# A change to a kernel

A Trainium2 kernel in raw Bass. Each change is traced through the code before it is run; then its result is given, and at the end why.

## The inputs

From the reference program:

~~~python
kernel_name = 'mk_gnn_ffn_d2_gnn_r8_13be2c'
~~~

The reference program's inputs, by name, type and shape:

~~~text
x: float32 [2500, 1024]
src: int32 [40000]
dst: int32 [40000]
edge_weight: float32 [40000]
L0_gnn_W: float32 [1024, 1024]
L0_ffn_ln1_g: float32 [1024]
L0_ffn_ln1_b: float32 [1024]
L0_ffn_w1: float32 [512, 1024]
L0_ffn_b1: float32 [512]
L0_ffn_ln2_g: float32 [512]
L0_ffn_ln2_b: float32 [512]
L0_ffn_w2: float32 [1024, 512]
L0_ffn_b2: float32 [1024]
L1_gnn_W: float32 [4, 1024, 256]
L1_gnn_a_l: float32 [4, 256]
L1_gnn_a_r: float32 [4, 256]
L1_ffn_router_w: float32 [1024, 8]
L1_ffn_router_b: float32 [8]
L1_ffn_sw1: float32 [1024, 256]
L1_ffn_sb1: float32 [256]
L1_ffn_sw2: float32 [256, 1024]
L1_ffn_sb2: float32 [1024]
L1_ffn_rw1: float32 [8, 1024, 256]
L1_ffn_rb1: float32 [8, 256]
L1_ffn_rw2: float32 [8, 256, 1024]
L1_ffn_rb2: float32 [8, 1024]
~~~

## The kernel

This version passes the check below. Parts that the changes do not touch are left out, as marked.

~~~python
from contextlib import ExitStack
import concourse.bass as bass
from concourse import mybir
F32 = mybir.dt.float32
F32R = mybir.dt.float32r
BF16 = mybir.dt.bfloat16
I32 = mybir.dt.int32
U32 = mybir.dt.uint32
ALU = mybir.AluOpType
ACT = mybir.ActivationFunctionType
AX = mybir.AxisListType
P = 128
N_NODES = 2500
N_EDGES = 40000
D = 1024
KD = D // P
HALF = 512
EPS = 1e-5
NT = -(-N_NODES // P)
LAST = N_NODES - (NT - 1) * P
NPAD = NT * P
EP, EC = 125, 320
GT = 2
NG = (N_EDGES + NT * (GT * P - 1)) // (GT * P)
NE = NG * GT
# ... lines 26 to 28 left out
HEADS = 4
# ... lines 30 to 33 left out
NATIVE = 3
AHEAD = 4
EXPERTS = 8
EH = 256
TOPK = 2
NPAIR = NT * TOPK
PG = (N_NODES * TOPK + EXPERTS * (GT * P - 1)) // (GT * P)
PG += PG % 2
PT = PG * GT
# ... lines 43 to 47 left out
SPLIT_BEFORE = {max(0, at - 7): b for b, at in enumerate(BATCH_AT)}
TURN_BEFORE = {max(0, at - 5): b for b, at in enumerate(BATCH_AT)}
COPY_BEFORE = {max(0, at - 4): b for b, at in enumerate(BATCH_AT)}
# ... lines 51 to 59 left out
RING = 6
# ... lines 61 to 65 left out
    __getattr__ = dict.__getitem__
class Steps:
    def __init__(self, eng, sem):
        self.eng, self.sem, self.n = eng, sem, 0
    def done(self, ins):
        ins.then_inc(self.sem, 1)
        self.n = self.n + 1
    def link(self, ins):
        self.done(ins)
        self.eng.wait_ge(self.sem, self.n)
def at_least(eng, sem, value):
    if not isinstance(value, int) or value > 0:
        eng.wait_ge(sem, value)
class Item:
    def __init__(self, j, unroll, off):
        self.j, self.unroll, self.off = j, unroll, off
        self.i = j * unroll + off
    def buf(self, count):
# ... lines 84 to 90 stand in the diff
        def item(lag):
            if (first and b < lag) or (last and b >= lag):
                return None
            return Item(j, unroll, b - lag)
        body(item, b)
    for j in range(lead):
        for b in range(unroll):
            step(j, b, j == 0, False)
# ... lines 99 to 109 stand in the diff
        step(turns, b, False, True)
class Alloc:
    def __init__(self, nc, ctx):
        self.nc, self.ctx, self.sems = nc, ctx, []
        ctx.callback(self.end)
    def end(self):
        if self.sems:
            self.nc.clear_and_free_semaphores(self.sems)
            self.nc.all_engine_barrier()
    def sb(self, name, shape, dt=F32):
        return self.ctx.enter_context(self.nc.sbuf_tensor(name, shape, dt))
    def psum(self, name, shape, dt=F32):
        return self.ctx.enter_context(self.nc.psum_tensor(name, shape, dt))
    def sem(self, name):
        self.sems.append(self.nc.alloc_semaphore(name))
        return self.sems[-1]
def split_products(pe, out, lefts, rights, chunks, start=True, stop=True):
    for k in range(chunks):
        (lh, ll), (rh, rl) = lefts(k), rights(k)
        for n, (x, y) in enumerate(((lh, rh), (lh, rl), (ll, rh))):
            mm = pe.matmul(out, x, y, start=start and k == 0 and n == 0, stop=stop and k == chunks - 1 and n == 2)
    return mm
def stage_sort_and_project(nc, g):
    with ExitStack() as ctx:
        a = Alloc(nc, ctx)
        sb, sem = a.sb, a.sem
# ... lines 136 to 146 left out
        iota_g, iota_c, iota_r = sb("iota_g", [P, NG]), sb("iota_c", [P, NE]), sb("iota_r", [P, P])
# ... lines 148 to 151 left out
        ranked, of_group = sb("ranked", [P, 2, EC], I32), sb("of_group", [P, NG])
# ... lines 153 to 170 left out
        turned, z = a.psum("z0_turned", [P, 2, HALF]), a.psum("z0_z", [P, 2, HALF])
        counts, placed = a.psum("edge_counts", [P, HALF]), a.psum("placed", [P, 3, HALF])
# ... lines 173 to 179 left out
        (w_high, w_low, zeros_ready, lists_clear, pool_ready, iotas_ready, rows_ready, merge_used, in_row_ready, counted, v_done, x_in,
         pads_ready, abs_ready, sums_ready, quant_ready, quant_turned, quant_kept, to_row_ready, apart_ready,
         to_col_ready, placed_used) = (sem(n) for n in (
             "w_high w_low zeros_ready lists_clear pool_ready iotas_ready rows_ready merge_used in_row_ready counted v_done x_all_in "
             "x_pads_ready abs_ready sums_ready quant_ready quant_turned quant_kept to_row_ready apart_ready "
# ... lines 185 to 199 left out
        def _(sp):
            rows = lambda t: t.rearrange("(p c) -> p c", p=EP)
            sp.dma_start(dst_i[e, :], rows(g.dst)).then_inc(dst_in, 16)
            sp.dma_start(src_in[e, :], rows(g.src_in)).then_inc(edges_in, 16)
            sp.dma_start(w_in[e, :], rows(g.edge_weight)).then_inc(edges_in, 16)
# ... lines 205 to 210 left out
            def load_tile(n):
                count = LAST if n == NT - 1 else P
                at_least(sp, xn_ready, n - 1)
                sp.dma_start(x_ring[0:count, n % 2, :], g.x[n * P:n * P + count, :]).then_inc(x_ring_in[n % 2], 16)
# ... lines 215 to 249 left out
        def _(pool):
# ... lines 251 to 267 left out
            q.iota(iota_g[:], pattern=[[GT * P, NG]], base=0, channel_multiplier=0, **small).then_inc(iotas_ready, 1)
            pool.wait_ge(lists_clear, 16 * LISTS)
            pool.wait_ge(rows_ready, 1)
            for c in range(SCATTERED):
                k = c % LISTS
                at_least(pool, scattered[k], c // LISTS * 16)
                pool.indirect_dma_start(
                    out=g.lists[k], out_offset=bass.IndirectOffsetOnAxis(ap=row_i[0:EP, c:c + 1], axis=0),
                    in_=payload[0:EP, c, :], in_offset=None).then_inc(scattered[k], 16)
# ... lines 277 to 279 left out
        def _(pe):
# ... lines 281 to 297 left out
            def place_columns(columns):
                for j in columns:
                    pe.wait_ge(to_row_ready, j + 1)
                    pe.wait_ge(to_col_ready, j + 1)
                    for k, (bank, first, last) in enumerate(((0, True, True), (1, True, True), (2, True, False), (2, False, True))):
                        mm = t.matmul(placed[:, bank, 0:NE], to_row[e, j % RING, k, :], to_col[e, j % RING, :],
                                      start=j == 0 and first, stop=j == PLACED - 1 and last)
                    mm.then_inc(placed_used, 1)
# ... lines 306 to 334 left out
        def _(act):
# ... lines 336 to 338 left out
            def root(n):
                k = n % 2
                act.wait_ge(mv_ready, n + 1)
                s_.activation(std[:, k:k + 1], mv[:, k, 1:2], ACT.Sqrt, bias=g.eps[:, 0:1]).then_inc(std_ready, 1)
            for k in range(KD // 2):
                act.wait_ge(w_raw_in[k], 16)
                s_.copy(w_hi[:, 2 * k:2 * k + 2, :], w_raw[:, 2 * k:2 * k + 2, :]).then_inc(w_high, 1)
                if k == 1:
                    root(0)
            def apart(j):
                at_least(act, to_col_ready, j - 1)
                s_.activation(col_apart[e, j % 2, :], iota_c[e, :], ACT.Square, bias=minus_col[e, j:j + 1]).then_inc(apart_ready, 1)
            def to_columns(columns):
                for j in columns:
# ... lines 353 to 358 left out
                    act.wait_ge(apart_ready, j + 1)
                    at_least(act, placed_used, j - RING + 1)
                    s_.activation(to_col[e, j % RING, :], col_apart[e, j % 2, :], ACT.Relu, bias=ones_f[e, 0:1],
                                  scale=-1.0).then_inc(to_col_ready, 1)
            for s in range(SORT_STEPS):
                n = tile_of(s, 3)
                if n is not None:
                    act.wait_ge(z_ready, 2 * n + 2)
                    s_.copy(zout[:, n % 2, HALF:D], z[:, 1, :]).then_inc(z_copied, 1)
                n = tile_of(s, 1)
                if n is not None:
                    act.wait_ge(turned_ready, n + 1)
                    at_least(act, z_ready, 2 * (n - 1))
                    s_.copy(hi[:, n % 2].rearrange("p k n -> p (k n)"), turned[:].rearrange("p h n -> p (h n)")).then_inc(hi_ready, 1)
# ... lines 373 to 375 left out
                if n is not None:
# ... lines 377 to 380 left out
                    s_.activation(xn[:, k, :], x_ring[:, k, :], ACT.Identity, bias=nmr[:, k:k + 1],
                                  scale=rstd[:, k:k + 1]).then_inc(xn_ready, 1)
# ... lines 383 to 387 left out
                if n is not None:
                    act.wait_ge(z_ready, 2 * n + 1)
                    at_least(act, stored[n % 2], n // 2 * 16)
                    s_.copy(zout[:, n % 2, 0:HALF], z[:, 0, :]).then_inc(z_copied, 1)
                to_columns(columns[len(columns) // 2:])
                for m in quant_in(s):
                    act.wait_ge(quant_turned, m + 1)
                    if m < 4:
                        out = g.t1[:, :, m * P:(m + 1) * P]
                        src = turned[:].rearrange("p h (c n) -> p (h c) n", n=P)
                    else:
                        out = g.t2[:, :, (m - 4) * 2 * P:(m - 3) * 2 * P].rearrange("p c (a n) -> p a c n", a=2)
                        src = turned[:].rearrange("p a (c n) -> p a c n", n=P)
                    s_.copy(out, src).then_inc(quant_kept, 1)
        @block.vector
        def _(dve):
# ... lines 404 to 472 left out
            def to_rows(columns):
                for j in columns:
                    at_least(dve, placed_used, j - RING + 1)
                    v.scalar_tensor_tensor(out=to_row[e, j % RING], in0=iota_r[e].unsqueeze(1).to_broadcast([EP, 4, P]),
                                           scalar=at_row[e, j:j + 1],
                                           in1=held[e, j, :].unsqueeze(2).to_broadcast([EP, 4, P]),
                                           op0=ALU.is_equal, op1=ALU.mult).then_inc(to_row_ready, 1)
            def arrived(n):
                dve.wait_ge(raw_in[n % 2], 16 * (n // 2 + 1))
            def absolute_sum(m):
# ... lines 483 to 485 left out
                if m == 7:
                    dve.wait_ge(raw_used, SUMS + 8)
                    v.tensor_reduce(abs_all[:], abs_sum[:], AX.X, ALU.add).then_inc(abs_ready, 1)
# ... lines 489 to 573 left out
def gather_groups(nc, pool, r, g, table):
    for i in range(NG):
        at_least(pool, r.multiplied, i - 3)
        for q in range(GT):
            slot = i % 4 * GT + q
            pool.indirect_dma_start(
                out=r.rows[:, slot, :], out_offset=None, in_=table,
                in_offset=bass.IndirectOffsetOnAxis(ap=g.src[:, i * GT + q:i * GT + q + 1], axis=0),
            ).then_inc(r.gathered[slot], 16)
# ... lines 583 to 588 left out
            **{s: a.sem(f"g0_{s}") for s in ("multiplied", "pace")})
        share = a.sb("g0_share", [P, 4, P])
        goes = a.sb("g0_goes", [P, 4, P], F32R)
# ... lines 592 to 663 left out
def stage_first_ffn(nc, g):
    with ExitStack() as ctx:
        a = Alloc(nc, ctx)
        sb = lambda n, s, dt=F32: a.sb(f"f0_{n}", s, dt)
# ... lines 668 to 678 left out
        rows = sb("rows", [P, 2, D])
# ... lines 680 to 730 left out
        def _(pe):
# ... lines 732 to 748 left out
            for s in range(STEPS):
# ... lines 750 to 782 left out
                if n is not None:
# ... lines 784 to 792 left out
                    mm.then_inc(h2_ready, 1)
        @block.scalar
        def _(act):
            s_ = nc.scalar
            s_.copy(t1[:].rearrange("p c n -> p (c n)"), g.t1[:].rearrange("p c n -> p (c n)")).then_inc(t1_ready, 1)
# ... lines 798 to 804 left out
            for s in range(STEPS):
                if s <= 3:
                    high(s)
                for k, (first, end, at) in enumerate(FIRST_NORM):
                    if at == s:
                        act.wait_ge(mv_ready, end)
                        s_.activation(std[:, first:end], mv[:, first:end, 1], ACT.Sqrt, bias=eps_eps[:, 0:1],
                                      scale=1.0 + EPS).then_inc(std_ready, 1)
                for k, (first, end, at) in enumerate(SECOND_NORM):
                    if at == s:
                        act.wait_ge(mv2_ready, end)
                        s_.activation(std2[:, first:end], mv2[:, first:end, 1], ACT.Sqrt,
                                      bias=g.eps[:, 0:1]).then_inc(std2_ready, 1)
                n = tile_of(s, 0)
                if n is not None:
                    act.wait_ge(rstd_ready, 1 + max(k for k in range(len(FIRST_NORM)) if FIRST_NORM[k][0] <= n))
                    at_least(act, turned_ready, n - 1)
                    s_.activation(rows[:, n % 2, :], g.x_all[:, n, :], ACT.Identity, bias=nmr[:, n:n + 1],
                                  scale=rstd[:, n:n + 1]).then_inc(rows_ready, 1)
# ... lines 824 to 830 left out
                if n is not None:
# ... lines 832 to 835 left out
                    s_.activation(rows2[:, n % 2, :], hidden[:, n, :], ACT.Identity, bias=nmr2[:, n:n + 1],
                                  scale=rstd2[:, n:n + 1]).then_inc(rows2_ready, 1)
                n = tile_of(s, 2, 1)
                if n is not None:
# ... lines 840 to 843 left out
                    s_.copy(hi2[:, n % 2].rearrange("p k n -> p (k n)"), turned[:, n % 2, :]).then_inc(hi2_ready, 1)
# ... lines 845 to 933 left out
    done = Z_FIRST
# ... lines 935 to 938 left out
        done = upto
def stage_attention(nc, g):
    with ExitStack() as ctx:
        a = Alloc(nc, ctx)
        sb = lambda n, s, dt=F32: a.sb(f"t_{n}", s, dt)
# ... lines 944 to 956 left out
        apart = sb("apart", [P, 8, P], F32R)
# ... lines 958 to 964 left out
        PAIRS, SC = NT // GT, 4 * HEADS
# ... lines 966 to 985 left out
        def _(sp):
# ... lines 987 to 989 left out
            for k, (n, count) in enumerate(BLOCKS):
                sp.dma_start(g.place_rows[n:n + count, :], place_turned[0:count, k, :]).then_inc(places_stored, 16)
            sp.wait_ge(scores_done, 1)
            sp.dma_start(g.el.rearrange("(t p) h -> p t h", p=P), g.scores[:, :, 0:HEADS]).then_inc(el_stored, 16)
            for t in range(NT):
                sp.wait_ge(z_kept, 2 * t + 2)
                sp.dma_start(g.z1[t * P:(t + 1) * P, :], zout[:, t % 2, :]).then_inc(stored[t % 2], 16)
# ... lines 997 to 1000 left out
        def _(pool):
            q = nc.gpsimd
            pool.wait_ge(el_stored, 16)
            for n in range(NE):
                at_least(pool, taken, n - EL_LEAD)
                q.indirect_dma_start(
                    out=g.edge_el[:, n, :], out_offset=None, in_=g.el,
                    in_offset=bass.IndirectOffsetOnAxis(ap=g.src[:, n:n + 1], axis=0),
                ).then_inc(el_in[BATCH_OF[n]], 16)
        @block.tensor
        def _(pe):
# ... lines 1012 to 1021 left out
            def score_pair(i):
# ... lines 1023 to 1026 left out
                for c in range(KD):
                    for m, part in enumerate((pair_hi, pair_lo)):
                        mm = t.matmul(masked[0:SC, k, 0:GT * P], g.att[:, c, :], part[:, k, c, :],
                                      start=c == 0 and m == 0, stop=c == KD - 1 and m == 1)
                mm.then_inc(scores_ready, 1)
# ... lines 1032 to 1050 left out
            def z_product(j):
# ... lines 1052 to 1062 left out
                mm = t.matmul(z[:, h, :], left[:, k, c, :], right[:, c, h * HALF:(h + 1) * HALF],
                              start=c == 0 and part == 0, stop=c == KD - 1 and part == 2)
                if (j + 1) % (PRODUCTS // 2) == 0:
                    mm.then_inc(z_ready, 1)
                if j % PRODUCTS == PRODUCTS // 2 and n + 1 < NT:
                    turn_tile(n + 1, NT + n + 1)
            def turn_rows(b):
                pe.wait_ge(parts_ready, b + 1)
# ... lines 1071 to 1075 left out
            def mask_chunk(n):
# ... lines 1077 to 1079 left out
                pe.wait_ge(apart_ready, n + 1)
                at_least(pe, taken, n - 2)
                t.matmul(masked[:, n % 3, :], apart[:, n % 8, :], never[:].rearrange("p h n -> p (h n)"),
# ... lines 1083 to 1096 left out
        def _(act):
            s = nc.scalar
            def high(n, count):
                act.wait_ge(turned_ready, count + 1)
                if count < NT:
                    at_least(act, scores_ready, n // GT - 1)
                    s.copy(pair_hi[:, n // GT % 2, :, n % GT * P:(n % GT + 1) * P],
                           bank_of(count)[:].rearrange("p h (c n) -> p (h c) n", n=P)).then_inc(hi_ready, 1)
                else:
                    at_least(act, z_ready, 2 * (n - 1))
                    s.copy(hi[:, n % 2].rearrange("p k n -> p (k n)"),
                           bank_of(count)[:].rearrange("p h n -> p (h n)")).then_inc(hi_ready, 1)
            def normed(n):
                s.activation(g.x_all[:, n, :], g.x_all[:, n, :], ACT.Identity, bias=nmr[:, n:n + 1],
                             scale=rstd[:, n:n + 1]).then_inc(xn_odd, 1)
            s.activation(std[:], g.node_mv[:, :, 1], ACT.Sqrt, bias=g.eps[:, 0:1]).then_inc(std_ready, 1)
# ... lines 1113 to 1120 left out
            for k in range(KD // 2):
# ... lines 1122 to 1124 left out
                s.copy(w_hi[:, 2 * k:2 * k + 2, :], w_raw[:, 2 * k:2 * k + 2, :]).then_inc(w_high, 1)
            def keep(j):
# ... lines 1127 to 1129 left out
                s.copy(zout[:, n % 2, h * HALF:(h + 1) * HALF], z[:, h, :]).then_inc(z_kept, 1)
            def set_apart(n):
                at_least(act, masked_ready, n - 7)
                s.activation(apart[:, n % 8, :], g.iota1[:], ACT.Square,
                             bias=minus_place[:, n:n + 1]).then_inc(apart_ready, 1)
            def rows(b):
                act.wait_ge(rows_turned, b + 1)
                at_least(act, masked_ready, BATCH_AT[b - 1] if b else 0)
                s.copy(el_rows[0:2 * BATCH, b % 2, :], row_bank[0:2 * BATCH, :]).then_inc(rows_ready, 1)
            act.wait_ge(pick_ready, 1)
            ahead = 5
            for n, products in attention_turns():
# ... lines 1142 to 1144 left out
                else:
                    if n in COPY_BEFORE:
                        rows(COPY_BEFORE[n])
# ... lines 1148 to 1155 left out
        def _(dve):
            v = nc.vector
            st = Steps(dve, v_done)
            def low(n, count):
                dve.wait_ge(hi_ready, count + 1)
                if count < NT:
                    tokens = slice(n % GT * P, (n % GT + 1) * P)
                    at_least(dve, scores_ready, n // GT - 1)
                    v.tensor_tensor(pair_lo[:, n // GT % 2, :, tokens], bank_of(count)[:].rearrange("p h (c n) -> p (h c) n", n=P),
                                    pair_hi[:, n // GT % 2, :, tokens].bitcast(F32), ALU.subtract).then_inc(lo_ready, 1)
                    return
                v.tensor_tensor(lo[:, n % 2].rearrange("p k n -> p (k n)"), bank_of(count)[:].rearrange("p h n -> p (h n)"),
# ... lines 1168 to 1182 left out
            for k, (n, count) in enumerate(BLOCKS):
                v.tensor_copy(place_turned[0:count, k, :], row_bank[0:count, k * P:(k + 1) * P]).then_inc(places_kept, 1)
# ... lines 1185 to 1213 left out
            def parts(b):
# ... lines 1215 to 1218 left out
                edges = g.edge_el[:, chunks, :]
                whole = edges.rearrange("p n h -> p h n")
                st.link(v.tensor_scalar(far[:, 0:size], g.place[:, chunks], 0.0, -FAR, ALU.is_equal, ALU.mult))
                st.link(v.tensor_tensor(edges, edges, far[:, 0:size].unsqueeze(2).to_broadcast([P, size, HEADS]), ALU.add))
                st.link(v.tensor_copy(el_parts[:, b % 2, :, 0, 0:size], whole))
                v.tensor_tensor(el_parts[:, b % 2, :, 1, 0:size], whole, el_parts[:, b % 2, :, 0, 0:size].bitcast(F32),
                                ALU.subtract).then_inc(parts_ready, 1)
            def take(n):
                dve.wait_ge(masked_ready, n + 1)
                q = n % GT
                v.tensor_reduce(largest[:, q, :], masked[:, n % 3, :].rearrange("p (h n) -> p h n", h=HEADS), AX.X,
                                ALU.max).then_inc(taken, 1)
                if q == GT - 1:
                    tile = dve.value_load(g.ntile[0:1, n // GT:n // GT + 1], min_val=0, max_val=NT - 1)
                    to = by_flat[:, bass.ds(tile * HEADS, HEADS)]
# ... lines 1234 to 1239 left out
                        parts(SPLIT_BEFORE[n])
                    take(n)
                for j in products:
                    if j % PRODUCTS == PRODUCTS // 2:
                        m = j // PRODUCTS
                        if m + 1 < NT:
                            low(m + 1, NT + m + 1)
                        dve.wait_ge(turned_ready, min(NT + m + 2, 2 * NT))
                        v.memset(g.x_all[:, m, :], 0.0)
            er, shift = g.scores[:, :, HEADS:2 * HEADS], by_node[:]
            st.link(v.tensor_tensor(shift, shift, er, ALU.add))
            v.scalar_tensor_tensor(out=g.scores[:, :, 0:HEADS], in0=shift, scalar=SLOPE, in1=shift, op0=ALU.mult,
                                   op1=ALU.max)
def stage_second_graph(nc, g):
    with ExitStack() as ctx:
        a = Alloc(nc, ctx)
        r = Named(
            rows=a.sb("g1_rows", [P, 4 * GT, D]),
# ... lines 1258 to 1286 stand in the diff
            for j in range(NG // AHEAD):
                at_least(sp, comes_ready, AHEAD * (j - 1))
                rows = g.place_rows[j * AHEAD * GT:(j + 1) * AHEAD * GT, :].rearrange("n p -> (n p)")
# ... lines 1290 to 1296 stand in the diff
            act.wait_ge(parts_ready, 1)
# ... lines 1298 to 1340 stand in the diff
            parts_of = ((0, HALF), (HALF, NATIVE * HF))
            def high(it, c):
                first, last = parts_of[c]
                t.matmul(sums[:, it.buf(2), c, 0:last - first], goes[:, it.buf(4), 1, :], scaled_hi[:, it.buf(2), first:last],
                         start=True, stop=False)
            def whole(it, h, n, q, start, stop):
# ... lines 1347 to 1353 stand in the diff
                    pe.wait_ge(scaled_ready, it.i + 1)
                    at_least(pe, added, it.i - 1)
# ... lines 1356 to 1370 stand in the diff
                    pe.wait_ge(r.gathered[k * GT + 1], (it.turn(4) + 1) * 16)
                    pe.wait_ge(r.gathered[k * GT], (it.turn(4) + 1) * 16)
                    whole(it, NATIVE, HEADS, 1, True, False)
                    whole(it, NATIVE, NATIVE, 0, False, True)
                    high(it, 1)
                    pe.wait_ge(share_v, it.i + 1)
                    for h in range(NATIVE):
                        whole(it, h, h, 0, False, False)
                    pe.wait_ge(split_ready, it.i + 1)
                    for c, (first, last) in enumerate(parts_of):
# ... lines 1381 to 1404 stand in the diff
                    to, tot = flat[:, bass.ds(tile * D, D)], totals_flat[:, bass.ds(tile * HEADS, HEADS)]
                    dve.wait_ge(r.multiplied, it.i + 1)
# ... lines 1407 to 1425 stand in the diff
                                    ALU.is_equal).then_inc(goes_ready, 1)
                if it:
# ... lines 1428 to 1456 stand in the diff
    for m in range(EH // P):
        cols = slice(m * P, (m + 1) * P)
        mm = split_products(t, out[:, m * GT * P:(m + 1) * GT * P], lambda c: (w_hi[:, c, cols], w_lo[:, c, cols]),
                            lambda c: (x_hi[:, c, :], x_lo[:, c, :]), KD)
    return mm
def expert_output(t, out, h_hi, h_lo, w_hi, w_lo, q):
    tokens = slice(q * P, (q + 1) * P)
    for h in range(2):
        cols = slice(h * HALF, (h + 1) * HALF)
        mm = split_products(t, out[:, h, :], lambda m: (h_hi[:, m, tokens], h_lo[:, m, tokens]),
                            lambda m: (w_hi[:, m, cols], w_lo[:, m, cols]), EH // P)
    return mm
def stage_shared_expert(nc, g):
    with ExitStack() as ctx:
        a = Alloc(nc, ctx)
        sb = lambda n, s, dt=F32: a.sb(f"s_{n}", s, dt)
        w1_hi, w1_lo = sb("w1_hi", [P, KD, EH], F32R), sb("w1_lo", [P, KD, EH], F32R)
        w2_hi, w2_lo = sb("w2_hi", [P, 2, D], F32R), sb("w2_lo", [P, 2, D], F32R)
# ... lines 1475 to 1477 left out
        x2, rows, kept = sb("x2", [P, 4, D]), sb("rows", [P, 2, GT, D]), sb("kept", [P, NT // GT, GT * P])
        raw_of = kept[:].rearrange("p i n -> p (i n)")[:, 0:GT * D], rows[:, 1].rearrange("p q d -> p (q d)")
# ... lines 1480 to 1485 left out
        turned, y = a.psum("s_turned", [P, 2, HALF]), a.psum("s_y", [P, GT, 2, HALF])
        hidden, logits = a.psum("s_hidden", [P, 2, GT * P]), a.psum("s_logits", [P, HALF])
# ... lines 1488 to 1499 left out
        def _(sp):
# ... lines 1501 to 1516 left out
            for s in range(STEPS):
# ... lines 1518 to 1521 left out
                if i is not None:
                    sp.wait_ge(m.rows_ready, (i + 1) * GT)
                    sp.dma_start(g.xn3[i * GT * P:(i + 1) * GT * P, :].rearrange("(q p) d -> p q d", p=P),
                                 rows[:, i % 2]).then_inc(rows_out[i % 2], 16)
# ... lines 1526 to 1544 left out
        def _(pe):
            t = nc.tensor
            def turn(i, q):
                n = i * GT + q
                pe.wait_ge(m.rows_ready, n + 1)
                at_least(pe, m.lo_ready, n)
                for c in range(KD):
                    tr = t.transpose(turned[:, c // 4, (c % 4) * P:(c % 4 + 1) * P], rows[:, i % 2, q, c * P:(c + 1) * P],
                                     g.ident[:])
                tr.then_inc(m.turned_ready, 1)
            def output(i, q):
# ... lines 1556 to 1560 left out
                for h in range(2):
                    cols = slice(h * HALF, (h + 1) * HALF)
                    mm = split_products(t, y[:, q, h, :], h_part, lambda c: (w2_hi[:, c, cols], w2_lo[:, c, cols]), 2)
                mm.then_inc(m.y_ready, 1)
            for s in range(STEPS):
# ... lines 1566 to 1572 left out
                for q in range(GT):
                    i = pair_of(s, 2)
                    if i is not None:
                        turn(i, q)
# ... lines 1577 to 1580 left out
                if i is not None:
# ... lines 1582 to 1586 left out
                    for c in range(2):
                        cols = slice(c * P, (c + 1) * P)
                        mm = split_products(t, hidden[:, c, :], lambda k: (w1_hi[:, k, cols], w1_lo[:, k, cols]),
                                       lambda k: (hi[:, k, :], lo[:, k, :]), KD)
                    mm.then_inc(m.hidden_ready, 1)
# ... lines 1592 to 1594 left out
                    for k in range(KD):
                        t.matmul(logits[parts, 0:GT * P], rw_parts[:, k, :], hi[:, k, :], start=k == 0, stop=False)
                        mm = t.matmul(logits[0:EXPERTS, 0:GT * P], rw_hi[:, k, :], lo[:, k, :], start=False, stop=k == KD - 1)
                    mm.then_inc(m.logit_ready, 1)
        @block.scalar
        def _(act):
            s_ = nc.scalar
            def high(i, q):
                act.wait_ge(m.turned_ready, i * GT + q + 1)
                at_least(act, m.logit_ready, i)
                s_.copy(hi[:, :, q * P:(q + 1) * P], turned[:].rearrange("p h (c n) -> p (h c) n", n=P)).then_inc(m.hi_ready, 1)
            def normed(i, q):
# ... lines 1607 to 1613 left out
                s_.activation(rows[:, i % 2, q, :], g.x_all[:, n, :], ACT.Identity, bias=nmr[:, n:n + 1],
                              scale=rstd[:, n:n + 1]).then_inc(m.rows_ready, 1)
            def high_parts(k):
                act.wait_ge(raw_in[k], 16)
                s_.copy((w1_hi, w2_hi)[k][:].rearrange("p a b -> p (a b)"), raw_of[k]).then_inc(m.w_high, 1)
            high_parts(0)
            for s in range(STEPS):
                for q in range(GT):
# ... lines 1622 to 1625 left out
                    if i is not None:
                        if q == 0:
                            act.wait_ge(m.mv_ready, (i + 1) * GT)
                            s_.activation(std[:, i * GT:(i + 1) * GT], mv[:, i * GT:(i + 1) * GT, 1], ACT.Sqrt,
                                          bias=g.eps[:, 0:1]).then_inc(m.std_ready, 1)
                        normed(i, q)
                if s == 1:
                    high_parts(1)
                    act.wait_ge(m.small_in, 64)
                    s_.copy(rw_hi[:], rw[:]).then_inc(m.w_high, 1)
                i = pair_of(s, 2)
                if i is not None:
                    act.wait_ge(m.hidden_ready, i + 1)
                    for c in range(2):
                        at_least(act, m.split_ready, 2 * (i - 1) + c + 1)
                        s_.activation(act_out[:, c, :], hidden[:, c, :], ACT.Gelu, bias=bias1[:, c:c + 1]).then_inc(m.act_ready, 1)
                    act.wait_ge(m.logit_ready, i + 1)
                    s_.copy(kept[parts, i, :], logits[parts, 0:GT * P]).then_inc(m.logit_kept, 1)
# ... lines 1644 to 1731 left out
def stage_route(nc, g):
    with ExitStack() as ctx:
        a = Alloc(nc, ctx)
        sb = lambda n, s, dt=F32: a.sb(f"r_{n}", s, dt)
# ... lines 1736 to 1798 left out
        def _(act):
            act.wait_ge(shifted, 1)
            nc.scalar.activation(probs[:], probs[:], ACT.Exp).then_inc(exps, 1)
            act.wait_ge(is_col_ready, 1)
            for c in range(NPAIR):
                for k in range(2):
                    nc.scalar.activation(at_pair[:, c, 1 + k, :], is_col[:, c, :], ACT.Copy,
                                         scale=prob_parts[:, k, c:c + 1].bitcast(F32)).then_inc(probs_placed, 1)
        @block.tensor
        def _(pe):
# ... lines 1809 to 1817 left out
            for n, m in enumerate(ORDER):
# ... lines 1819 to 1821 left out
                for c in range(m * STEP, (m + 1) * STEP):
                    last = n == len(ORDER) - 1 and c == (m + 1) * STEP - 1
                    if m < PAIR_STEPS:
                        mm = t.matmul(sorted_pairs[:, 0:3 * PT], at_row[:, c, :],
                                      at_pair[:, c].rearrange("p a n -> p (a n)"), start=c == 0, stop=last)
                    else:
                        mm = t.matmul(sorted_pairs[:, 0:PT], at_row[:, c, :], at_spare[:, c - NPAIR, :], start=False,
                                      stop=last)
            mm.then_inc(pairs_sorted, 1)
# ... lines 1831 to 1948 left out
        sb = lambda n, s, dt=F32: a.sb(f"e_{n}", s, dt)
# ... lines 1950 to 1953 left out
        rows = g.shared[:].rearrange("p (k q d) -> p k q d", k=2, q=GT)
# ... lines 1955 to 1964 left out
        gathered = [[a.sem(f"e_gathered{k}{q}") for q in range(GT)] for k in range(2)]
# ... lines 1966 to 2161 left out
def build(nc, x, src, dst, edge_weight, W0, ln1_g, ln1_b, w1, b1, ln2_g, ln2_b, w2, b2, W1, a_l, a_r,
# ... lines 2163 to 2165 left out
    g = Named(
# ... lines 2167 to 2171 left out
        place_rows=nc.dram_tensor("place_rows", [NE, P], BF16, kind="Internal").ap(),
# ... lines 2173 to 2179 left out
        g.src = a.sb("edge_src", [P, NE], I32)
# ... lines 2181 to 2185 left out
        g.unit, g.scale = a.sb("unit", [P, 2]), a.sb("scale", [P, 2])
# ... lines 2187 to 2195 left out
        g.edge_el = shared[:, ends[1]:ends[2]].rearrange("p (t h) -> p t h", t=NE)
# ... lines 2197 to 2235 left out
~~~

## The check

Each version is built for the chip and then run in the instruction-level simulator with its race detector on. The run must end, and the outputs must be finite and agree with the reference within bounds. A version can fail by a data race, a semaphore race, a deadlock, NaN or inf, wrong values, a read of memory that it has not written, or a refusal by the build. The simulator fills memory that was never written with NaN and refuses most reads of bytes that still belong to an earlier tile.

## Change 1, to the kernel above

~~~diff
--- before.py
+++ after.py
@@ -84,7 +84,7 @@
         return self.off % count
     def turn(self, count):
         return self.j * (self.unroll // count) + self.off // count
-def in_steps(eng, count, unroll, body, steps=None, per_step=0, lead=1):
+def in_steps(eng, count, unroll, body, steps=None, per_turn=0, lead=1):
     turns = count // unroll
     assert turns * unroll == count
     def step(j, b, first, last):
@@ -99,11 +99,11 @@
     entry = steps.n if steps else 0
     with eng.Fori(lead, turns - 1) as j:
         if steps:
-            steps.n = entry + (j - lead) * (unroll * per_step)
+            steps.n = entry + (j - lead) * per_turn
         for b in range(unroll):
             step(j, b, False, False)
     if steps:
-        steps.n = entry + (turns - 1 - lead) * unroll * per_step
+        steps.n = entry + (turns - 1 - lead) * per_turn
     for b in range(unroll):
         step(turns - 1, b, False, False)
     for b in range(unroll):
@@ -1258,29 +1258,29 @@
             gathered=[a.sem(f"g1_gathered{k}") for k in range(4 * GT)],
             **{s: a.sem(f"g1_{s}") for s in ("multiplied", "pace")})
         goes = a.sb("g1_goes", [P, 4, GT, P], F32R)
-        comes = a.sb("g1_comes", [P, 2, GT, P], F32R)
+        comes = a.sb("g1_comes", [P, 4, GT, P], F32R)
         place_of = a.sb("g1_place_of", [P, 2, AHEAD * GT * P], BF16)
-        apart = a.sb("g1_apart", [P, 2, GT * P])
-        lanes, minus_lane, one = a.sb("g1_lanes", [P, P]), a.sb("g1_minus_lane", [P, 1]), a.sb("g1_one", [P, 1])
+        lanes, lane = a.sb("g1_lanes", [P, P]), a.sb("g1_lane", [P, 1])
         parts = a.sb("g1_parts", [P, NT, 2, 2 * HEADS], F32R)
         node = a.sb("g1_node", [P, 4, 2, 2 * HEADS], F32R)
-        factor = a.sb("g1_factor", [P, 4, GT, HEADS])
-        of_node, score = a.sb("g1_of_node", [P, GT, 2 * HEADS]), a.sb("g1_score", [P, GT, HEADS])
+        factor = a.sb("g1_factor", [P, 2 * AHEAD, GT, HEADS])
+        of_node, score = a.sb("g1_of_node", [P, AHEAD * GT, 2 * HEADS]), a.sb("g1_score", [P, AHEAD * GT, HEADS])
         share = a.sb("g1_share", [P, 2, HEADS + 1, P])
         scaled_hi, scaled_lo = a.sb("g1_scaled_hi", [P, 2, D], F32R), a.sb("g1_scaled_lo", [P, 2, D], F32R)
-        of_edge_bank = a.psum("g1_of_edge", [P, HALF])
-        of_edge = of_edge_bank[:, 0:GT * 4 * HEADS].rearrange("p (q n) -> p q n", q=GT)
+        of_edge_banks = a.psum("g1_of_edge", [P, 2, HALF])
+        of_edge = of_edge_banks[:, :, 0:AHEAD * GT * 4 * HEADS].rearrange("p b (k q n) -> p b k q n", k=AHEAD, q=GT)
         place_in = [a.sem(f"g1_place_in{k}") for k in range(2)]
         sums, totals = a.psum("g1_sums", [P, 2, 2, HALF]), a.psum("g1_totals", [P, 2, HALF])
-        (parts_ready, goes_ready, apart_ready, comes_ready, node_ready, of_edge_ready, score_ready, factor_ready,
+        (lane_ready, parts_ready, goes_ready, comes_ready, node_ready, of_edge_ready, score_ready, factor_ready,
          share_v, share_a, scaled_ready, split_ready, added, v_done) = (
             a.sem(f"g1_{n}") for n in (
-                "parts_ready", "goes_ready", "apart_ready", "comes_ready", "node_ready", "of_edge_ready",
+                "lane_ready", "parts_ready", "goes_ready", "comes_ready", "node_ready", "of_edge_ready",
                 "score_ready", "factor_ready", "share_v", "share_a", "scaled_ready",
                 "split_ready", "added", "v_done"))
         flat = g.x_all[:].rearrange("p t d -> p (t d)")
         totals_flat = g.sums[:].rearrange("p t h -> p (t h)")
         parts_flat = parts[:].rearrange("p t a h -> p (t a h)")
+        SCORED, SCALED, SUMMED, KEPT = AHEAD + 1, AHEAD + 2, AHEAD + 3, AHEAD + 4
         block = ctx.enter_context(nc.Block())
         @block.sync
         def _(sp):
@@ -1290,7 +1290,34 @@
                 sp.dma_start(place_of[:, j % 2, :], rows.partition_broadcast(P)).then_inc(place_in[j % 2], 16)
         @block.gpsimd
         def _(pool):
-            gather_groups(nc, pool, r, g, g.z1)
+            q = nc.gpsimd
+            def gather(i):
+                at_least(pool, r.multiplied, i - 3)
+                for c in range(GT):
+                    slot = i % 4 * GT + c
+                    q.indirect_dma_start(
+                        out=r.rows[:, slot, :], out_offset=None, in_=g.z1,
+                        in_offset=bass.IndirectOffsetOnAxis(ap=g.src[:, i * GT + c:i * GT + c + 1], axis=0),
+                    ).then_inc(r.gathered[slot], 16)
+            def come(i):
+                if i >= NG:
+                    return
+                if i % AHEAD == 0:
+                    pool.wait_ge(place_in[i // AHEAD % 2], (i // AHEAD // 2 + 1) * 16)
+                at_least(pool, of_edge_ready, i - 3)
+                at = i % AHEAD * GT * P
+                q.tensor_scalar(comes[:, i % 4].rearrange("p q n -> p (q n)"),
+                                place_of[:, i // AHEAD % 2, at:at + GT * P], lane[:, 0:1], None,
+                                ALU.is_equal).then_inc(comes_ready, 1)
+            for i in range(NG):
+                gather(i)
+                if i == 0:
+                    pool.wait_ge(lane_ready, 1)
+                if i < AHEAD:
+                    come(2 * i)
+                    come(2 * i + 1)
+                else:
+                    come(i + AHEAD)
         @block.scalar
         def _(act):
             s = nc.scalar
@@ -1298,43 +1325,35 @@
             def body(item, b):
                 it = item(0)
                 if it:
-                    k, m, at = it.buf(4), it.buf(2), it.off % AHEAD * GT * P
-                    act.wait_ge(place_in[it.off // AHEAD], (it.j + 1) * 16)
-                    s.activation(apart[:, m, :], place_of[:, it.off // AHEAD, at:at + GT * P], ACT.Square,
-                                 bias=minus_lane[:, 0:1]).then_inc(apart_ready, 1)
                     at_least(act, of_edge_ready, it.i - 3)
                     act.sem_inc(r.pace, 1)
                     tile = act.value_load(g.ntile[0:1, bass.ds(it.i, 1)], min_val=0, max_val=NT - 1)
-                    s.copy(node[:, k].rearrange("p a h -> p (a h)"),
+                    s.copy(node[:, it.buf(4)].rearrange("p a h -> p (a h)"),
                            parts_flat[:, bass.ds(tile * 4 * HEADS, 4 * HEADS)]).then_inc(node_ready, 1)
-                    act.wait_ge(apart_ready, it.i + 1)
-                    at_least(act, of_edge_ready, it.i - 1)
-                    s.activation(comes[:, m].rearrange("p q n -> p (q n)"), apart[:, m, :], ACT.Relu, bias=one[:, 0:1],
-                                 scale=-1.0).then_inc(comes_ready, 1)
-                it = item(2)
+                it = item(SCALED)
                 if it:
-                    k, m = it.buf(4), it.buf(2)
+                    k, m, f = it.buf(4), it.buf(2), it.buf(2 * AHEAD)
                     act.wait_ge(r.gathered[k * GT + 1], (it.turn(4) + 1) * 16)
-                    act.wait_ge(factor_ready, it.i + 1)
+                    act.wait_ge(factor_ready, it.turn(AHEAD) + 1)
                     act.wait_ge(goes_ready, it.i + 1)
                     at_least(act, r.multiplied, it.i - 1)
                     for h in range(NATIVE):
                         cols = slice(h * HF, (h + 1) * HF)
                         ins = s.activation(scaled_hi[:, m, cols], r.rows[:, k * GT + 1, cols], ACT.Copy,
-                                           scale=factor[:, k, 1, h:h + 1])
+                                           scale=factor[:, f, 1, h:h + 1])
                     ins.then_inc(scaled_ready, 1)
-                    for n, q, h in ((2, 0, 2), (3, 0, 3), (4, 1, NATIVE)):
+                    for n, q, h in ((1, 0, 1), (2, 0, 2), (3, 0, 3), (4, 1, NATIVE)):
                         ins = s.activation(share[:, m, n, :], goes[:, k, q, :].bitcast(F32), ACT.Copy,
-                                           scale=factor[:, k, q, h:h + 1])
+                                           scale=factor[:, f, q, h:h + 1])
                     ins.then_inc(share_a, 1)
-                it = item(1)
-                if it:
-                    k = it.buf(4)
-                    act.wait_ge(score_ready, it.i + 1)
-                    at_least(act, r.multiplied, it.i - 3)
-                    s.activation(factor[:, k].rearrange("p q h -> p (q h)"), score[:].rearrange("p q h -> p (q h)"),
-                                 ACT.Exp).then_inc(factor_ready, 1)
-            in_steps(act, NG, 2 * AHEAD, body, lead=1)
+                it = item(SCORED)
+                if it and it.off % AHEAD == 0:
+                    f = it.buf(2 * AHEAD)
+                    act.wait_ge(score_ready, it.turn(AHEAD) + 1)
+                    at_least(act, r.multiplied, it.i - AHEAD)
+                    s.activation(factor[:, f:f + AHEAD].rearrange("p k q h -> p (k q h)"),
+                                 score[:].rearrange("p q h -> p (q h)"), ACT.Exp).then_inc(factor_ready, 1)
+            in_steps(act, NG, 2 * AHEAD, body, lead=2)
         @block.tensor
         def _(pe):
             t = nc.tensor
@@ -1347,7 +1366,7 @@
                 t.matmul(sums[:, it.buf(2), h // 2, h % 2 * HF:(h % 2 + 1) * HF], share[:, it.buf(2), n, :],
                          r.rows[:, it.buf(4) * GT + q, h * HF:(h + 1) * HF], start=start, stop=stop)
             def body(item, b):
-                it = item(3)
+                it = item(SUMMED)
                 if it:
                     k, m = it.buf(4), it.buf(2)
                     pe.wait_ge(goes_ready, it.i + 1)
@@ -1356,15 +1375,15 @@
                     high(it, 0)
                 it = item(1)
                 if it:
-                    m = it.buf(2)
                     pe.wait_ge(comes_ready, it.i + 1)
                     pe.wait_ge(node_ready, it.i + 1)
-                    at_least(pe, score_ready, it.i)
+                    if it.off % AHEAD == 0:
+                        at_least(pe, score_ready, it.turn(AHEAD) - 1)
                     for q in range(GT):
-                        mm = t.matmul(of_edge[:, q, :], comes[:, m, q, :], node[:, it.buf(4)].rearrange("p a h -> p (a h)"),
-                                      start=True, stop=True)
+                        mm = t.matmul(of_edge[:, it.buf(2 * AHEAD) // AHEAD, it.buf(AHEAD), q, :], comes[:, it.buf(4), q, :],
+                                      node[:, it.buf(4)].rearrange("p a h -> p (a h)"), start=True, stop=True)
                     mm.then_inc(of_edge_ready, 1)
-                it = item(3)
+                it = item(SUMMED)
                 if it:
                     k, m = it.buf(4), it.buf(2)
                     pe.wait_ge(share_a, it.i + 1)
@@ -1381,24 +1400,22 @@
                         t.matmul(sums[:, m, c, 0:last - first], goes[:, k, 1, :], scaled_lo[:, m, first:last],
                                  start=False, stop=True)
                     for q in range(GT):
-                        mm = t.matmul(totals[:, m, 0:HEADS], goes[:, k, q, :].bitcast(F32), factor[:, k, q, :],
-                                      start=q == 0, stop=q == GT - 1)
+                        mm = t.matmul(totals[:, m, 0:HEADS], goes[:, k, q, :].bitcast(F32),
+                                      factor[:, it.buf(2 * AHEAD), q, :], start=q == 0, stop=q == GT - 1)
                     mm.then_inc(r.multiplied, 1)
-            in_steps(pe, NG, 4, body, lead=2)
+            in_steps(pe, NG, 2 * AHEAD, body, lead=2)
         @block.vector
         def _(dve):
             v = nc.vector
             st = Steps(dve, v_done)
             st.link(v.tensor_tensor(lanes[:], g.ident[:], g.iota1[:], ALU.mult))
-            st.link(v.tensor_reduce(minus_lane[:], lanes[:], AX.X, ALU.add))
-            st.done(v.tensor_scalar(minus_lane[:], minus_lane[:], -1.0, None, ALU.mult))
-            st.done(v.memset(one[:], 1.0))
+            v.tensor_reduce(lane[:], lanes[:], AX.X, ALU.add).then_inc(lane_ready, 1)
             st.link(v.tensor_copy(parts[:, :, 0, :], g.scores[:]))
             v.tensor_tensor(parts[:, :, 1, :], g.scores[:], parts[:, :, 0, :].bitcast(F32),
                             ALU.subtract).then_inc(parts_ready, 1)
             flat_score = score[:].rearrange("p q h -> p (q h)")
             def body(item, b):
-                it = item(4)
+                it = item(KEPT)
                 if it:
                     m = it.buf(2)
                     tile = dve.value_load(g.ntile[0:1, bass.ds(it.i, 1)], min_val=0, max_val=NT - 1)
@@ -1407,19 +1424,22 @@
                     at_least(dve, added, it.i)
                     v.tensor_tensor(tot, tot, totals[:, m, 0:HEADS], ALU.add)
                     v.tensor_tensor(to, to, sums[:, m].rearrange("p h n -> p (h n)"), ALU.add).then_inc(added, 1)
-                new, it, old = item(0), item(1), item(2)
+                new, old = item(SCORED), item(SCALED)
+                it = new if new and new.off % AHEAD == 0 else None
                 if it:
-                    dve.wait_ge(of_edge_ready, it.i + 1)
-                    st.done(v.tensor_reduce(of_node[:], of_edge.rearrange("p q (a h) -> p q h a", a=2), AX.X, ALU.add))
+                    f = it.buf(2 * AHEAD)
+                    dve.wait_ge(of_edge_ready, it.i + AHEAD)
+                    st.done(v.tensor_reduce(of_node[:], of_edge[:, f // AHEAD].rearrange("p k q (a h) -> p (k q) h a", a=2),
+                                            AX.X, ALU.add))
                 if new:
                     at_least(dve, r.multiplied, new.i - 3)
                     dve.sem_inc(r.pace, 1)
                     v.tensor_scalar(goes[:, new.buf(4), 0, :], g.iota1[:], g.place[:, bass.ds(new.i * GT, 1)], None,
                                     ALU.is_equal)
                 if it:
-                    at_least(dve, factor_ready, it.i)
+                    at_least(dve, factor_ready, it.turn(AHEAD))
                     dve.wait_ge(v_done, st.n)
-                    st.done(v.tensor_tensor(score[:], g.edge_el[:, bass.ds(it.i * GT, GT), :],
+                    st.done(v.tensor_tensor(score[:], g.edge_el[:, bass.ds(it.i * GT, AHEAD * GT), :],
                                             of_node[:, :, HEADS:2 * HEADS], ALU.add))
                 if new:
                     v.tensor_scalar(goes[:, new.buf(4), 1, :], g.iota1[:], g.place[:, bass.ds(new.i * GT + 1, 1)], None,
@@ -1428,29 +1448,26 @@
                     dve.wait_ge(v_done, st.n)
                     st.done(v.scalar_tensor_tensor(out=flat_score, in0=flat_score, scalar=SLOPE, in1=flat_score,
                                                    op0=ALU.mult, op1=ALU.max))
-                def shared_out(h):
-                    return v.tensor_scalar(share[:, old.buf(2), h, :], goes[:, old.buf(4), 0, :].bitcast(F32),
-                                           factor[:, old.buf(4), 0, h:h + 1], None, ALU.mult)
                 if old:
+                    k, m, f = old.buf(4), old.buf(2), old.buf(2 * AHEAD)
                     dve.wait_ge(goes_ready, old.i + 1)
-                    dve.wait_ge(factor_ready, old.i + 1)
+                    dve.wait_ge(factor_ready, old.turn(AHEAD) + 1)
                     at_least(dve, r.multiplied, old.i - 1)
-                    shared_out(0)
+                    v.tensor_scalar(share[:, m, 0, :], goes[:, k, 0, :].bitcast(F32), factor[:, f, 0, 0:1], None,
+                                    ALU.mult).then_inc(share_v, 1)
                 if it:
                     dve.wait_ge(v_done, st.n)
                     v.tensor_tensor(score[:], score[:], of_node[:, :, 0:HEADS], ALU.subtract).then_inc(score_ready, 1)
                 if old:
-                    k, m = old.buf(4), old.buf(2)
-                    shared_out(1).then_inc(share_v, 1)
                     dve.wait_ge(scaled_ready, old.i + 1)
                     for h in range(NATIVE):
                         cols = slice(h * HF, (h + 1) * HF)
                         ins = v.scalar_tensor_tensor(out=scaled_lo[:, m, cols], in0=r.rows[:, k * GT + 1, cols],
-                                                     scalar=factor[:, k, 1, h:h + 1],
+                                                     scalar=factor[:, f, 1, h:h + 1],
                                                      in1=scaled_hi[:, m, cols].bitcast(F32), op0=ALU.mult,
                                                      op1=ALU.subtract)
                     ins.then_inc(split_ready, 1)
-            in_steps(dve, NG, 4, body, st, 3, lead=2)
+            in_steps(dve, NG, 2 * AHEAD, body, st, 6, lead=2)
 def split_vector(v, low, whole, high, ready):
     v.tensor_tensor(low, whole, high.bitcast(F32), ALU.subtract).then_inc(ready, 1)
 def expert_hidden(t, out, w_hi, w_lo, x_hi, x_lo):
~~~

### Trace

1. The hunks in order.
- `in_steps`: `per_step` becomes `per_turn`; `steps.n` advances by `per_turn` each turn.
- Allocations: `comes` gets 4 slots, `factor` 8, `of_node` and `score` AHEAD*GT = 8 rows; `apart`, `minus_lane` and `one` go, `lane` arrives; `of_edge_banks` is [P, 2, HALF]; `lane_ready` replaces `apart_ready`; the lags are SCORED 5, SCALED 6, SUMMED 7, KEPT 8.
- Pool: an inline `gather`, and `come`, which writes `comes` from `place_of` and `lane`.
- ACT: the `apart` and `comes` work goes; share 1 moves here; Exp runs once per batch of 4; lead 2.
- PE: new lags; `of_edge` is indexed by batch parity; unroll 8.
- DVE: builds `lane`; scores per batch; writes share 0 only; `in_steps(..., st, 6, lead=2)`.

2. Counts. NG = (40000 + 20·255) // 256 = 45100 // 256 = 176, NE = 352, turns = 176 / 8 = 22, batches = 44. The scored branch runs when `new.off % AHEAD == 0`, with off = b − 5, so at b = 1 (off −4) and b = 5 (off 0). That is two batches a turn with three `st.done` each, which gives 6 and matches `per_turn`. The lines that define `Item.buf` and `turn` are printed: at off −4, turn(4) = 2j − 1 = i // 4 and buf(8) = 4. Both hold.

3. Do the lags survive the first and last turns of `step`? In turn 0, `b < lag` drops lag 8 entirely, and turn 1 gives off −8..−1, i = 0..7. In the drain turn 22, `b >= lag` keeps all eight steps for lag 8, i = 168..175. For lag 5 it keeps i = 171..175, with the last batch head 172 at b = 1. No item is lost or doubled. In the `Fori` from j = 2, the smallest wait value is ACT's `it.i - AHEAD` = 12 − 4 = 8, which is positive.

4. Space and operands. PSUM holds `of_edge_banks` 2 banks, `sums` 4 and `totals` 2, for 8 of 8. Each batch uses 4·2·16 = 128 of 512 columns. SBUF: `comes` gains 2 KiB per partition and `apart` frees 2 KiB. Pool's `tensor_scalar` has only SBUF operands, which respects the Trainium skill's page PSUM — Partial Sum Buffer, where GpSimd has no PSUM access. On `is_equal` with a pointer scalar and an F32R output on GpSimd, the Trainium skill does not say. The old Relu(1 − (place − lane)²) and the new `is_equal` agree on integer values.

5. Pool and `place_of`. `come(0)` follows `pool.wait_ge(lane_ready, 1)`, which DVE's `tensor_reduce(lane...)` raises. `place_in` waits: i = 0 needs [0] ≥ 16, i = 4 needs [1] ≥ 16, i = 8 needs [0] ≥ 32. SP loads batch j = 2 into slot 0 after `comes_ready ≥ 4·(2−1)`, so come 0..3 have finished with it. Slot `comes[:, i % 4]` was last read by of_edge(i−4), whose completion makes `of_edge_ready` = i − 3, the value that `come` waits for.

6. Is there a cycle through Pool's queue? The order is gather(0), come 0,1, …, gather(3), come 6,7, gather(4), come(8). gather(4) needs `multiplied ≥ 1`. On PE, of_edge(i) sits at step i + 1, and the group-0 products end in step 7, after of_edge(6). That needs come(6), issued before gather(4). In general group i − 4 ends in step i + 3, behind of_edge(i+2), and come(i+2) was issued at Pool trip i − 2. come(i+4) needs of_edge(i), at step i + 1. ACT at step 4 needs `of_edge_ready ≥ 1`. At step 5 its Exp needs `score_ready ≥ 1`, and DVE's step 5 needs `of_edge_ready ≥ 4`, given at PE step 4 from node(3) at ACT step 3. PE's of_edge(8) at step 9 needs `score_ready ≥ 1`, already given. Every wait points to an earlier step, so no cycle forms.

7. The `of_edge` banks. Batch B writes bank B % 2 after `score_ready ≥ B − 1`, raised by the last DVE instruction of batch B − 2. That instruction follows waits on `v_done` that cover the batch's `tensor_reduce`. The reduce of batch B waits for `of_edge_ready ≥ 4B + 4`, while PE works in the other bank. Bank conflicts are excluded.

8. `score`, `of_node`, `factor`. The write to `score` in batch B waits for `factor_ready ≥ B`, so the Exp of batch B − 1 has read it. `of_node` was last read by the `score_ready` instruction of batch B − 1. For B = 1, DVE passed `factor_ready ≥ 1` at step 6 (old = 0), and the Exp behind it waited on `score_ready ≥ 1`; that orders the step-9 reduce. Exp for head i = 8 writes slots 0..3 after `multiplied ≥ 4`, so groups 0..3 are finished on PE. PE had waited on `share_a`, `share_v` and `split_ready` for them, which covers the ACT and DVE reads. `share_v` is waited on before `whole(it, h, h, 0)`, and `share_a` earlier still, so share 1 from ACT is ordered.

9. The removed ACT block took two waits with it: `act.wait_ge(apart_ready, it.i + 1)` and `at_least(act, of_edge_ready, it.i - 1)`. What orders `act.value_load` against the previous `s.copy(node...)`, which takes its address from the loaded `tile` through `bass.ds`? In the old code copy(i−1) preceded the apart activation of step i on ACT, and later waits in step i − 1 depended on downstream work. Now steps 0..4 hold only the `of_edge_ready ≥ i − 3` wait, `sem_inc(r.pace)`, the load and the copy. That wait covers copy(i−4), the last user of `node` slot i % 4 through of_edge(i−4). The node buffer itself is closed by it. How the builder assigns registers to successive loads is not printed; the old order also placed no completion wait on copy(i−1) before load i, since `apart_ready` reached only apart(i−1), issued before that copy, and `of_edge_ready ≥ i − 2` only of_edge(i−3). The removal opens no memory access.

10. `goes` and the semaphores. goes(new) waits for `multiplied ≥ new.i − 3`, the PE readers of slot new.i − 4. At DVE step s, new = s − 5 needs group s − 9, finished at PE step s − 2, and KEPT needs group s − 8, at PE step s − 1. Both are reachable. Each of `comes_ready`, `score_ready`, `factor_ready`, `share_v` and `lane_ready` has one incrementing engine. `gathered[slot]` is re-incremented by gather(i) only after `multiplied ≥ i − 3`, behind the PE and ACT waits on the earlier value. `place_in[0]` reaches 32 only after `comes_ready ≥ 4`, behind Pool's wait for 16. Consecutive `come` instructions write different slots and read nothing that Pool wrote.

11. Weighing. The counts, slots, banks and waits close on printed lines, and no certain fault is found. The riskiest new access is Pool's write to `comes[:, i % 4]` with its read of `place_of`. It is closed by `at_least(pool, of_edge_ready, i - 3)`, the `place_in` wait, and SP's `comes_ready` wait. The open risk is whether the build accepts that GpSimd `tensor_scalar` with an F32R output. The forecast is a pass.

Verdict before the run: it passes the check (chance of passing: 62 in 100).

### Result

The version passed the check. It also gave the right result on a Trainium2 chip.

## Why change 1 passed

A near version failed with a data race:

~~~text
PsumBankConflict: PSUM bank conflict (core 0): PE WRITE(g1_of_edge) and the earlier DVE READ(g1_of_edge) both use PSUM bank 0, partitions 0-31, and nothing orders them: the earlier instruction is DVE instruction #2302 and engine PE is only synchronized with DVE instructions through #2301.
Prior Instruction I-23079 : DVE TensorReduce wait:S[g1_of_edge_ready]>=4 out=[dt.float32@g1_of_node_set:[[64, 128], [1, 64]]] in=[dt.float32@g1_of_edge_set:[[512, 128], [16, 8], [1, 8], [8, 2]]] op=AluOpType.add axis=AxisListType.X  update:S[g1_v_done]++1
[cut]
~~~

From that version to this one:

~~~diff
--- before.py
+++ after.py
@@ -1268,6 +1268,6 @@
         share = a.sb("g1_share", [P, 2, HEADS + 1, P])
         scaled_hi, scaled_lo = a.sb("g1_scaled_hi", [P, 2, D], F32R), a.sb("g1_scaled_lo", [P, 2, D], F32R)
-        of_edge_bank = a.psum("g1_of_edge", [P, HALF])
-        of_edge = of_edge_bank[:, 0:2 * AHEAD * GT * 4 * HEADS].rearrange("p (k q n) -> p k q n", k=2 * AHEAD, q=GT)
+        of_edge_banks = a.psum("g1_of_edge", [P, 2, HALF])
+        of_edge = of_edge_banks[:, :, 0:AHEAD * GT * 4 * HEADS].rearrange("p b (k q n) -> p b k q n", k=AHEAD, q=GT)
         place_in = [a.sem(f"g1_place_in{k}") for k in range(2)]
         sums, totals = a.psum("g1_sums", [P, 2, 2, HALF]), a.psum("g1_totals", [P, 2, HALF])
@@ -1381,5 +1381,5 @@
                         at_least(pe, score_ready, it.turn(AHEAD) - 1)
                     for q in range(GT):
-                        mm = t.matmul(of_edge[:, it.buf(2 * AHEAD), q, :], comes[:, it.buf(4), q, :],
+                        mm = t.matmul(of_edge[:, it.buf(2 * AHEAD) // AHEAD, it.buf(AHEAD), q, :], comes[:, it.buf(4), q, :],
                                       node[:, it.buf(4)].rearrange("p a h -> p (a h)"), start=True, stop=True)
                     mm.then_inc(of_edge_ready, 1)
@@ -1430,5 +1430,5 @@
                     f = it.buf(2 * AHEAD)
                     dve.wait_ge(of_edge_ready, it.i + AHEAD)
-                    st.done(v.tensor_reduce(of_node[:], of_edge[:, f:f + AHEAD].rearrange("p k q (a h) -> p (k q) h a", a=2),
+                    st.done(v.tensor_reduce(of_node[:], of_edge[:, f // AHEAD].rearrange("p k q (a h) -> p (k q) h a", a=2),
                                             AX.X, ALU.add))
                 if new:
~~~

The weak place was `of_edge`. PE now starts writing the next batch while DVE's reduce of the previous one may still run. The wait that PE places ahead of the batch's first write, `at_least(pe, score_ready, it.turn(AHEAD) - 1)`, covers batch B − 2, not B − 1.

The near version kept both batches in one bank, `a.psum("g1_of_edge", [P, HALF])`, in disjoint halves of 128 columns. Its message names DVE's `tensor_reduce` with `g1_of_edge_ready>=4`, the reduce of batch 0. The PE write is cut from the message. It is likely group 4 or 5: for batch 1 the wait value is 0 and `at_least` emits nothing. Groups 6 and 7 come after PE's wait on `scaled_ready` for group 0, which follows that reduce through `factor_ready` and `score_ready`.

The rule comes from the Trainium skill's page PSUM — Partial Sum Buffer, and the message agrees: two engines in one bank and quadrant collide even at different addresses.

This version allocates `[P, 2, HALF]`. PE writes bank `it.buf(2 * AHEAD) // AHEAD` and DVE reads `of_edge[:, f // AHEAD]`, so neighbouring batches use different banks. A bank returns at batch B after `score_ready` ≥ B − 1, raised by batch B − 2's final subtract, which follows `v_done` waits covering that batch's reduce. The extra bank fits: 2 + 4 + 2 = 8.

Before the change, one bank was safe because `at_least(pe, score_ready, it.i)` covered the group just before.

The trace in hindsight. Step 7 decided it.

Step 3, "the smallest wait value is ... 8", is false: at j = 2, `score_ready ≥ it.turn(AHEAD) - 1` is 3.

Step 6, "Every wait points to an earlier step", is false: ACT's step-5 Exp waits on `score_ready` from DVE's step 5.

Step 9, "took two waits with it", is false: three went, `place_in` too, which `come` now carries (step 5). Step 9 also rested on unprinted register assignment and on the old order.

The build and the chip run settle step 4's doubt about GpSimd `is_equal` with an F32R output.

To carry over. When a change lets PE write the next batch into PSUM while VectorE still reads the previous one, map each batch to its bank, not its columns. Check that PE's wait covers the last reader of that bank.
